# A change to a kernel

A Trainium2 kernel in raw Bass for eight cores. Each change is traced through the code before it is run; then its result is given, and at the end why.

## The inputs

The reference program's inputs, by name, type and shape, before any split over the cores:

~~~text
L0_attn_hidden_states: float32 [8, 256, 128]
L0_attn_W_qkv: float32 [2048, 128]
L0_attn_conv_w: float32 [2048, 1, 4]
L0_attn_W_z: float32 [1024, 128]
L0_attn_W_b: float32 [16, 128]
L0_attn_W_a: float32 [16, 128]
L0_attn_dt_bias: float32 [16]
L0_attn_A_log: float32 [16]
L0_attn_norm_weight: float32 [64]
L0_attn_W_out: float32 [128, 1024]
L0_ffn_Win: float32 [128, 64]
L0_ffn_bin_: float32 [64]
L0_ffn_W1: float32 [64, 16]
L0_ffn_b1: float32 [64, 16]
L0_ffn_W2: float32 [64, 16]
L0_ffn_b2: float32 [64]
L0_ffn_Wout: float32 [64, 128]
L0_ffn_bout: float32 [128]
L1_attn_Wq: float32 [16, 128, 64]
L1_attn_Wk: float32 [16, 128, 64]
L1_attn_Wv: float32 [16, 128, 64]
L1_attn_Wp: float32 [1024, 128]
L1_attn_bp: float32 [128]
L1_attn_rel_table: float32 [33, 16]
L1_ffn_Wg: float32 [128, 8]
L1_ffn_We: float32 [8, 128, 128]
L1_ffn_be: float32 [8, 128]
~~~

## The kernel

This version passes the check below. Parts that the changes do not touch are left out, as marked.

~~~python
from contextlib import ExitStack
import concourse.bass as bass
from concourse import mybir
ALU = mybir.AluOpType
ACT = mybir.ActivationFunctionType
F32 = mybir.dt.float32
AX_X = mybir.AxisListType.X
PART = 128
BANK = 512
TOKENS = 2 * PART
WIDTH = 128
LN_EPS = 1e-5
RMS_EPS = 1e-6
MASKED = -1e30
HEADS, KH, REP, DK, TAPS = 16, 8, 2, 64, 4
KEYS, VALS = KH * DK, HEADS * DK
QT, VT = KEYS // PART, VALS // PART
BLK = 3 * PART
CH = 32
# ... lines 20 to 32 stand in the diff
        self.tiles = [ctx.enter_context(nc.psum_tensor(f"bank{s}", [PART, BANK], F32)) for s in range(8)]
        self.filled_sem = [ctx.enter_context(nc.semaphore(f"bank{s}_filled")) for s in range(8)]
        self.used_sem = [ctx.enter_context(nc.semaphore(f"bank{s}_used")) for s in range(8)]
        self.products, self.finishes, self.place, self.turn = [0] * 8, [0] * 8, {}, 0
    def take(self, name, finishes=1):
        s, self.turn = self.turn, (self.turn + 1) % 8
        assert name not in self.place, name
        before = self.finishes[s]
        self.products[s] += 1
        self.finishes[s] += finishes
        self.place[name] = (s, self.products[s], before, self.finishes[s])
        return self.tiles[s]
    def tile(self, name):
        return self.tiles[self.place[name][0]]
    def filled(self, name):
        return self.filled_sem[self.place[name][0]]
    def used(self, name):
        return self.used_sem[self.place[name][0]]
    def free_at(self, name):
        s, _, before, _ = self.place[name]
        return self.used_sem[s], before
# ... lines 54 to 59 left out
class LayerNorm:
# ... lines 61 to 76 left out
    def run_output(self, dve, g, dst, src):
        dve.wait_ge(self.moments, 2 * g + 2)
        dve.wait_ge(self.roots, 2 * g + 2)
        return self.nc.vector.tensor_scalar(dst, src, self.mv[g][:, 0:1], self.rstd[g][:], ALU.subtract, ALU.mult)
def heads_of(ap, d=DK):
    return ap.rearrange("p (n d) -> p n d", d=d)
def sandwich(nc, ins, out):
    with ExitStack() as ctx:
        def sb(name, shape):
            return ctx.enter_context(nc.sbuf_tensor(name, shape, F32))
        def sem(name):
            return ctx.enter_context(nc.semaphore(name))
        def part_of(whole, at, *shape):
            size = 1
            for n in shape:
                size *= n
            flat_part = whole[:, at:at + size]
            if len(shape) == 1:
                return flat_part
            if len(shape) == 2:
                return flat_part.rearrange("p (a b) -> p a b", b=shape[1])
            return flat_part.rearrange("p (a b c) -> p a b c", b=shape[1], c=shape[2])
        banks = Banks(nc, ctx)
        starts, ones, eps = sb("starts", [PART, BLK]), sb("ones", [1, PART]), sb("eps", [PART, 2])
        ident = starts[:, 0:PART]
        before = sb("before", [PART, EXPERTS, EXPERTS])
        x_res = sb("x_res", [PART, 2, WIDTH])
        small, dt_A = sb("small", [PART, 8 * TAPS + 1]), sb("dt_A", [HEADS, 2])
        wqkv, wz, wba = sb("wqkv", [PART, 2 * KEYS + VALS]), sb("wz", [PART, VALS]), sb("wba", [PART, 2 * HEADS])
# ... lines 106 to 110 left out
        wq, wk, wv = part_of(wqkv, 0, AHEADS * AD), part_of(wqkv, AHEADS * AD, AHEADS * AD), wz
# ... lines 112 to 114 left out
        minus_A = sb("minus_A", [HEADS, 2])
        xn = sb("xn", [PART, 2, WIDTH])
        xnT_pad = sb("xnT_pad", [PART, TAPS - 1 + TOKENS])
        xnT = xnT_pad[:, TAPS - 1:]
        yk_yq = sb("yk_yq", [PART, 8 * TOKENS])
        yk, yq = part_of(yk_yq, 0, 4, TOKENS), part_of(yk_yq, 4 * TOKENS, 4, TOKENS)
        Y_tile = sb("Y_tile", [PART, 2, VALS])
        beta_exp, beta = sb("beta_exp", [PART, 2 * HEADS]), sb("beta", [PART, 2 * HEADS])
        a_row, gate = sb("a_row", [HEADS, TOKENS]), sb("gate", [HEADS, TOKENS])
        rows = sb("rows", [HEADS, BLK + TOKENS])
        chunk_rows, beta_ch = sb("chunk_rows", [PART, 2, CH]), sb("beta_ch", [PART, CH])
# ... lines 126 to 132 stand in the diff
        D, BK = part_of(D_tile, 0, HEADS, BLK), part_of(BK_tile, 0, HEADS, BLK)
        T_tiles, M_tiles = sb("T_tiles", [PART, 4 * HEADS * PART]), sb("M_tiles", [PART, 2 * HEADS * PART])
        TT, TB = ([part_of(T_tiles, (2 * n + g) * HEADS * PART, HEADS, PART) for g in range(2)] for n in range(2))
        wv_taps = part_of(M_tiles, 0, TAPS, VALS)
        MT = [part_of(M_tiles, g * HEADS * PART, HEADS, PART) for g in range(2)]
        V, Z = ([sb(f"{n}{g}", [PART, VALS]) for g in range(2)] for n in ("V", "Z"))
        U = V
        ssq, rms = ([sb(f"{n}{g}", [PART, HEADS]) for g in range(2)] for n in ("ssq", "rms"))
# ... lines 141 to 143 left out
        decay_dram = nc.dram_tensor("decay_dram", [HEADS, BLK], F32)
        chunk_dram = nc.dram_tensor("chunk_dram", [2, 2, HEADS, PART], F32)
        kk_dram = nc.dram_tensor("kk_dram", [2, KH, PART, CH], F32)
        T_dram, TB_dram = (nc.dram_tensor(n, [2, HEADS, NCH, CH, CH], F32) for n in ("T_dram", "TB_dram"))
# ... lines 148 to 150 left out
        hidden = [part_of(T_tiles, (2 + g) * HEADS * PART, TILES, PART) for g in range(2)]
        qT, kT, AV = ([part_of(D_tile, (2 * n + g) * 8 * PART, 8, PART) for g in range(2)] for n in range(3))
        probs = [part_of(yk_yq, i * 2 * TOKENS, 2, TOKENS) for i in range(AHEAD)]
        bias = part_of(BK_tile, 0, AHEADS, TOKENS)
        wp = part_of(BK_tile, AHEADS * TOKENS, AHEADS * AD)
        we = part_of(BK_tile, AHEADS * TOKENS + AHEADS * AD, EXPERTS * WIDTH)
        least = [sb(f"least{i}", [PART, 2]) for i in range(AHEAD)]
        sums, recip = ([sb(f"{n}{g}", [PART, AHEADS]) for g in range(2)] for n in ("sums", "recip"))
        PT = part_of(T_tiles, 0, AHEADS, TOKENS)
        AO, AOT = ([part_of(M_tiles, (2 * n + g) * AHEADS * AD, AHEADS * AD) for g in range(2)] for n in range(2))
# ... lines 161 to 169 left out
        made, zeroed = sem("constants_made"), sem("tiles_zeroed")
        in_x, in_small, in_k, in_q, in_v, in_z, in_out, in_ffn, in_table, in_attn, in_moe, in_bias, in_wp, in_we, in_taps = (
            sem(f"in_{n}") for n in ("x", "small", "k", "q", "v", "z", "out", "ffn", "table", "attn", "moe", "bias", "wp", "we", "taps"))
        normed = sem("normed")
        A_done, gate_steps, softplus, decays = sem("A_done"), sem("gate_steps"), sem("softplus"), sem("decays")
        beta_in, beta_steps = sem("beta_in"), sem("beta_steps")
        tapped, conv, silu = sem("tapped"), sem("conv"), sem("silu")
        v_scaled = sem("v_scaled")
        decay_out, decay_in, scanned = sem("decay_out"), [sem(f"decay_in{i}") for i in range(4)], sem("scanned")
# ... lines 179 to 185 stand in the diff
        gated, squared, summed, rooted, h_ready = (sem(n) for n in ("gated", "squared", "summed", "rooted", "h_ready"))
        res_delta, res_ffn, res_attn, res_moe = (sem(n) for n in ("res_delta", "res_ffn", "res_attn", "res_moe"))
        delta_out = sem("delta_out")
        ffn_prep, w2_scaled, bias_row, f_normed = sem("ffn_prep"), sem("w2_scaled"), sem("bias_row"), sem("f_normed")
        spread, bias_out = sem("table_spread"), sem("bias_out")
        a_normed, scored, exped, recips = sem("a_normed"), sem("scored"), sem("exped"), sem("recips")
        m_normed, gating, m_exped, mixing = sem("m_normed"), sem("gating"), sem("m_exped"), sem("mixing")
        stored = sem("stored")
        def half(h):
            return slice(h * BANK, (h + 1) * BANK)
        def head(n):
            return slice(n * DK, (n + 1) * DK)
        def near_cols(g, c):
            at = 2 * g * PART + c * CH
            return slice(at, at + CH)
        def pair(j):
            first = 4 * (j // 2) + j % 2
            return slice(first, first + 3, 2)
        DIAG = [slice(0, PART), slice(2 * PART, BLK)]
# ... lines 205 to 209 left out
        with nc.Block() as block:
            @block.tensor
            def _(pe):
                pe.wait_ge(made, 3)
                def transposed(name, src, n=1):
                    ps = banks.take(name)
                    pe.wait_ge(*banks.free_at(name))
                    for i in range(n):
                        last = nc.tensor.transpose(ps[:, i * PART:(i + 1) * PART], src[:, i * PART:(i + 1) * PART], ident)
                    last.then_inc(banks.filled(name), 1)
                def project(name, col):
                    ps = banks.take(name)
                    pe.wait_ge(*banks.free_at(name))
# ... lines 223 to 226 left out
                    last.then_inc(banks.filled(name), 1)
                ps = banks.take("xT")
                pe.wait_ge(*banks.free_at("xT"))
# ... lines 230 to 232 left out
                last.then_inc(banks.filled("xT"), 1)
# ... lines 234 to 238 left out
                ps = banks.take("beta")
                pe.wait_ge(*banks.free_at("beta"))
                for g in range(2):
                    last = nc.tensor.matmul(ps[:, g * HEADS:(g + 1) * HEADS], xnT[:, g * PART:(g + 1) * PART],
                                            wba[:, 0:HEADS], start=True, stop=True)
                last.then_inc(banks.filled("beta"), 1)
                ps = banks.take("rows")
                pe.wait_ge(*banks.free_at("rows"))
                nc.tensor.matmul(ps[0:HEADS, 0:TOKENS], wba[:, HEADS:2 * HEADS], xnT[:], start=True, stop=True)
                nc.tensor.matmul(ps[0:HEADS, TOKENS:2 * TOKENS], wba[:, 0:HEADS], xnT[:], start=True, stop=True
                                 ).then_inc(banks.filled("rows"), 1)
# ... lines 250 to 255 left out
                for i in range(4):
                    ps = banks.take(f"near{i}", finishes=4)
                    pe.wait_ge(*banks.free_at(f"near{i}"))
                    if i % 2 == 0:
                        pe.wait_ge(silu, i // 2 + 1)
                    for n in range(2):
                        k = keys(yk, pair(i).start + 2 * n)
                        for g in range(2):
                            at = (2 * n + g) * PART
                            cols = slice(g * PART, (g + 1) * PART)
                            last = nc.tensor.matmul(ps[:, at:at + PART], k[:, cols], k[:, cols], start=True, stop=True)
                    last.then_inc(banks.filled(f"near{i}"), 1)
                def values_in(g, h):
                    ps = banks.take(f"v{g}{h}")
                    pe.wait_ge(*banks.free_at(f"v{g}{h}"))
                    for tap in range(TAPS):
                        if g == 0 and h == 0:
                            pe.wait_ge(v_scaled, tap + 1)
                        at = g * PART + tap
                        last = nc.tensor.matmul(ps[:], xnT_pad[:, at:at + PART], wv_taps[:, tap, half(h)],
                                                start=(tap == 0), stop=(tap == TAPS - 1))
                    last.then_inc(banks.filled(f"v{g}{h}"), 1)
                def gate_z(g, h):
                    ps = banks.take(f"z{g}{h}")
                    pe.wait_ge(*banks.free_at(f"z{g}{h}"))
                    nc.tensor.matmul(ps[:], xnT[:, g * PART:(g + 1) * PART], wz[:, half(h)], start=True, stop=True
                                     ).then_inc(banks.filled(f"z{g}{h}"), 1)
# ... lines 283 to 285 left out
                pe.wait_ge(made, 8)
# ... lines 287 to 290 left out
                pe.wait_ge(*banks.free_at("ffn_bias"))
                nc.tensor.matmul(ps[0:1, 0:WIDTH], b2_col[:], wout_raw[:], start=True, stop=True
                                 ).then_inc(banks.filled("ffn_bias"), 1)
                def products(name, y, kh, parts):
                    ps = banks.take(f"{name}{kh}")
                    pe.wait_ge(*banks.free_at(f"{name}{kh}"))
# ... lines 297 to 301 left out
                    last.then_inc(banks.filled(f"{name}{kh}"), 1)
                for kh in range(KH):
                    products("kk", yk, kh, (0, 1))
                def each_head(name, h, left, right):
                    ps = banks.take(name)
                    pe.wait_ge(*banks.free_at(name))
# ... lines 308 to 310 left out
                    last.then_inc(banks.filled(name), 1)
                def far(g, i):
                    ps = banks.take(f"m{g}{i}")
                    pe.wait_ge(*banks.free_at(f"m{g}{i}"))
# ... lines 315 to 321 left out
                    last.then_inc(banks.filled(f"m{g}{i}"), 1)
# ... lines 323 to 339 left out
                def outputs(g, h):
                    ps = banks.take(f"o{g}{h}")
                    pe.wait_ge(*banks.free_at(f"o{g}{h}"))
# ... lines 343 to 345 left out
                    for n in range(HALF):
                        m = h * HALF + n
                        for j in range(g + 1):
                            at = (g + j) * PART
                            last = nc.tensor.matmul(ps[:, head(n)], BQ[:, m, at:at + PART], U[j][:, head(m)],
                                                    start=(j == 0), stop=(j == g))
                    last.then_inc(banks.filled(f"o{g}{h}"), 1)
# ... lines 353 to 356 left out
                def tail_out(g):
                    ps = banks.take(f"delta{g}")
                    pe.wait_ge(*banks.free_at(f"delta{g}"))
# ... lines 360 to 365 left out
                    last.then_inc(banks.filled(f"delta{g}"), 1)
# ... lines 367 to 400 left out
                def ffn(g):
                    pe.wait_ge(*banks.used_at(f"fT{g}"))
                    for i in range(2):
                        ps = banks.take(f"hid{g}{i}")
                        pe.wait_ge(*banks.free_at(f"hid{g}{i}"))
# ... lines 406 to 409 left out
                        last.then_inc(banks.filled(f"hid{g}{i}"), 1)
                    ps = banks.take(f"ffn{g}")
                    pe.wait_ge(*banks.free_at(f"ffn{g}"))
# ... lines 413 to 420 left out
                    last.then_inc(banks.filled(f"ffn{g}"), 1)
# ... lines 422 to 424 left out
                def attn_in(g):
                    pe.wait_ge(*banks.used_at(f"aT{g}"))
                    pe.wait_ge(in_attn, 16 * 4)
                    for i in range(2):
                        for name, w in (("aq", wq), ("ak", wk)):
                            ps = banks.take(f"{name}{g}{i}")
                            pe.wait_ge(*banks.free_at(f"{name}{g}{i}"))
                            for j in range(4):
                                c = (4 * i + j) * PART
                                last = nc.tensor.matmul(ps[:, j * PART:(j + 1) * PART], w[:, c:c + PART], axT[g][:],
                                                        start=True, stop=True)
                            last.then_inc(banks.filled(f"{name}{g}{i}"), 1)
                    for i in range(2):
                        ps = banks.take(f"av{g}{i}")
                        pe.wait_ge(*banks.free_at(f"av{g}{i}"))
# ... lines 440 to 460 stand in the diff
                        pe.wait_ge(exped, PAIRS * g + j + 1)
                        for e in range(2):
                            for b in range(g + 1):
                                c = slice(b * PART, (b + 1) * PART)
                                last = nc.tensor.transpose(ps[:, e * TOKENS + b * PART:e * TOKENS + (b + 1) * PART],
                                                           probs[j % AHEAD][:, e, c], ident)
                        last.then_inc(banks.filled(f"P{g}{j}"), 1)
                    def values(h):
                        ps = banks.take(f"pv{g}{h}")
                        pe.wait_ge(*banks.free_at(f"pv{g}{h}"))
                        for b in range(g + 1):
                            pe.wait_ge(*banks.used_at(f"av{b}{h}"))
                        for n in range(8):
                            m = 8 * h + n
                            if n % 4 < 2:
                                pe.wait_ge(*banks.used_at(f"P{g}{2 * (m // 4) + m % 2}"))
                            for b in range(g + 1):
                                last = nc.tensor.matmul(ps[:, head(n)], PT[:, m, b * PART:(b + 1) * PART],
# ... lines 479 to 491 stand in the diff
                        if j == 4:
                            if g == 1:
                                moe_experts(0)
                            values(0)
                    if g == 1:
                        moe_gates(0)
                    values(1)
                    if g == 1:
                        moe_shift(0)
                def attn_out(g):
# ... lines 502 to 505 left out
                    ps = banks.take(f"attn{g}")
                    pe.wait_ge(*banks.free_at(f"attn{g}"))
                    nc.tensor.matmul(ps[:, 0:WIDTH], ones[:], bp_row[:], start=True, stop=False)
                    for c in range(8):
                        if c % 4 == 0:
                            pe.wait_ge(*banks.used_at(f"oT{g}{c // 4}"))
                        at = slice(c * PART, (c + 1) * PART)
                        last = nc.tensor.matmul(ps[:, 0:WIDTH], AOT[g][:, at], wp[:, at], start=False, stop=(c == 7))
                    last.then_inc(banks.filled(f"attn{g}"), 1)
# ... lines 515 to 517 left out
                def moe_logits(g):
                    pe.wait_ge(in_moe, 32)
                    pe.wait_ge(*banks.used_at(f"mT{g}"))
                    ps = banks.take(f"logits{g}")
                    pe.wait_ge(*banks.free_at(f"logits{g}"))
                    nc.tensor.matmul(ps[:, 0:EXPERTS], mxT[g][:], wg[:], start=True, stop=True
                                     ).then_inc(banks.filled(f"logits{g}"), 1)
                def moe_experts(g):
                    pe.wait_ge(in_we, 16)
                    for i in range(2):
                        ps = banks.take(f"e{g}{i}")
                        pe.wait_ge(*banks.free_at(f"e{g}{i}"))
                        nc.tensor.matmul(ps[:], mxT[g][:], we[:, half(i)], start=True, stop=True
                                         ).then_inc(banks.filled(f"e{g}{i}"), 1)
# ... lines 532 to 534 left out
                def moe_gates(g):
                    ps = banks.take(f"gT{g}")
                    pe.wait_ge(*banks.free_at(f"gT{g}"))
                    pe.wait_ge(gating, GATING * (g + 1))
                    nc.tensor.matmul(ps[0:EXPERTS, 0:PART], gates[g][:], ident, start=True, stop=True
                                     ).then_inc(banks.filled(f"gT{g}"), 1)
                def moe_shift(g):
                    ps = banks.take(f"be{g}")
                    pe.wait_ge(*banks.free_at(f"be{g}"))
                    pe.wait_ge(*banks.used_at(f"gT{g}"))
                    nc.tensor.matmul(ps[:, 0:WIDTH], gatesT[g][:], be_rows[:], start=True, stop=True
                                     ).then_inc(banks.filled(f"be{g}"), 1)
# ... lines 547 to 557 left out
            def _(sp):
# ... lines 559 to 565 left out
                sp.dma_start(wv_taps.rearrange("p t c -> p (t c)"), ins["v_taps"].rearrange("t c -> (t c)").unsqueeze(0)
                             .to_broadcast([PART, TAPS * VALS])).then_inc(in_taps, 16)
# ... lines 568 to 573 left out
                for i, at in enumerate((0, BLK)):
                    sp.dma_start(chunk_dram[i].rearrange("g h n -> h g n"),
                                 rows[:, at:at + TOKENS].rearrange("h (g n) -> h g n", g=2)).then_inc(chunk_out, 16)
                sp.dma_start(decay_dram[:], rows[:, 0:BLK]).then_inc(decay_out, 16)
                sp.wait_ge(chunk_out, 32)
                for i in range(2):
                    sp.dma_start(chunk_rows[:, i, :], chunk_dram[i].rearrange("g h (c n) -> (g h c) n", n=CH)
                                 ).then_inc(chunk_in[i], 16)
                def spread_decays(i):
                    at = slice(4 * i, 4 * i + 4)
                    sp.dma_start(D[:, at, :], decay_dram[at, :].unsqueeze(0).to_broadcast([PART, 4, BLK])
                                 ).then_inc(decay_in[i], 16)
# ... lines 586 to 591 left out
                for g in range(2):
                    for r in range(REP):
                        at = (g * REP + r) * CH
                        sp.dma_start(B_ch[at:at + CH, :, :], kk_dram[g].rearrange("k (c j) i -> (k c) j i", j=CH)
# ... lines 596 to 607 left out
                sp.wait_ge(TB_made, 1)
                sp.dma_start(TB_dram[:].rearrange("g h c j i -> (g h c) j i"), TB_ch[:]).then_inc(TB_out, 16)
                sp.dma_start(T_dram[:].rearrange("g h c j i -> (g h c) j i"), T_ch[:]).then_inc(T_out, 16)
                sp.wait_ge(TB_out, 16)
                def spread_chunks(dst, src, g, arrived):
                    for c in range(NCH):
                        at = slice(c * CH, (c + 1) * CH)
                        sp.dma_start(dst[g][at, :, at], src[g, :, c].rearrange("h j i -> j h i")).then_inc(arrived[g], 16)
# ... lines 616 to 621 left out
                sp.dma_start(by_distance_dram[:], by_distance[:].unsqueeze(1).to_broadcast([AHEADS, PART, SPAN])
# ... lines 623 to 637 left out
            def _(pool):
# ... lines 639 to 641 left out
                nc.gpsimd.memset(starts[:], 0.0).then_inc(made, 1)
                pool.wait_ge(made, 1)
                for at in (0, 2 * PART):
                    nc.gpsimd.affine_select(starts[:, at:at + PART], starts[:, at:at + PART], pattern=[[-1, PART]],
                                            compare_op=ALU.not_equal, fill=1.0, base=0, channel_multiplier=1
                                            ).then_inc(made, 1)
                nc.gpsimd.memset(rows[:, PART * 2:PART * 2 + 1], 0.0).then_inc(made, 1)
                nc.gpsimd.memset(eye_chunk[:], 0.0).then_inc(made, 1)
                nc.gpsimd.memset(decay_ch[:], 0.0).then_inc(made, 1)
                pool.wait_ge(made, 6)
                nc.gpsimd.affine_select(eye_chunk[:], eye_chunk[:], pattern=[[1, CH], [-1, CH]],
                                        compare_op=ALU.not_equal, fill=1.0, base=0, channel_multiplier=0).then_inc(made, 1)
                pool.wait_ge(made, 7)
                nc.gpsimd.memset(xnT_pad[:, 0:TAPS - 1], 0.0).then_inc(made, 1)
                nc.gpsimd.tensor_copy(T_ch[:], eye_chunk[:]).then_inc(made, 1)
                pool.wait_ge(in_v, 16)
                pool.wait_ge(in_taps, 16)
                for tap in range(TAPS):
                    if tap == 1:
                        pool.wait_ge(gate_steps, 5)
# ... lines 662 to 683 stand in the diff
                    for c in range(NCH):
                        nc.gpsimd.memset(BK[c * CH:(c + 1) * CH, :, near_cols(g, c)], 0.0).then_inc(near_zeroed, 1)
                unscale, first = float(AD) ** 0.5, TOKENS - 1 - MAX_REL
                nc.gpsimd.memset(by_distance[:, TOKENS:SPAN], MASKED * unscale).then_inc(spread, 1)
                pool.wait_ge(in_table, 16)
                nc.gpsimd.tensor_scalar(by_distance[:, first:TOKENS], table[:], unscale, None, ALU.mult).then_inc(spread, 1)
                nc.gpsimd.tensor_scalar(by_distance[:, 0:first], table[:, 0:1].to_broadcast([AHEADS, first]), unscale,
                                        None, ALU.mult).then_inc(spread, 1)
                pool.wait_ge(near_zeroed, 2 * NCH)
                pool.wait_ge(in_ffn, 16 * 6)
                nc.gpsimd.tensor_tensor(w2_out[:], w2_out[:], ffn_cols[:, 2, :].unsqueeze(2)
                                        .to_broadcast([PART, TILES, WIDTH]), ALU.mult).then_inc(w2_scaled, 1)
                pool.wait_ge(w2_scaled, 1)
                nc.gpsimd.memset(before[:], 1.0).then_inc(made, 1)
                pool.wait_ge(made, 10)
                nc.gpsimd.affine_select(before[:], before[:], pattern=[[1, EXPERTS], [-1, EXPERTS]],
                                        compare_op=ALU.is_gt, fill=0.0, base=0, channel_multiplier=0).then_inc(made, 1)
            @block.scalar
            def _(act):
                act.preload_act_table_set("natural_log_exp_and_others")
                act.wait_ge(made, 1)
# ... lines 705 to 728 left out
                nc.scalar.activation(beta_exp[:], banks.tile("beta")[:, 0:2 * HEADS], ACT.Exp, scale=-1.0
# ... lines 730 to 733 left out
                nc.scalar.activation(a_row[:], ps[0:HEADS, 0:TOKENS], ACT.Identity, bias=dt_A[:, 0:1]).then_inc(gate_steps, 1)
# ... lines 735 to 746 left out
                nc.scalar.activation(rows[:, BLK:], ps[0:HEADS, TOKENS:2 * TOKENS], ACT.Exp, scale=-1.0
# ... lines 748 to 752 left out
                act.wait_ge(made, 4)
# ... lines 754 to 756 left out
                def keep_near(i, c):
                    act.wait_ge(*banks.filled_at(f"near{i}"))
                    at = slice(c * CH, (c + 1) * CH)
                    src = banks.tile(f"near{i}")[at, :].rearrange("p (n g i) -> p g n i", n=2, g=2)[:, :, :, at]
                    nc.scalar.activation(kk_near[at, :, pair(i), :], src, ACT.Copy).then_inc(banks.used(f"near{i}"), 1)
# ... lines 762 to 769 left out
                act.wait_ge(made, 6)
                nc.scalar.activation(decay_ch[:, :, 1:CH], chunk_rows[:, 0, 1:CH].unsqueeze(1)
                                     .to_broadcast([PART, CH, CH - 1]), ACT.Copy).then_inc(decay_spread, 1)
# ... lines 773 to 790 left out
                act.wait_ge(made, 3)
                for t in TB + TT:
                    nc.scalar.activation(t[:], ident.unsqueeze(1).to_broadcast([PART, HEADS, PART]), ACT.Copy, scale=0.0
# ... lines 794 to 805 left out
                def roots(g):
                    for h in range(2):
                        act.wait_ge(summed, 2 * g + h + 1)
                        at = slice(h * HALF, (h + 1) * HALF)
                        nc.scalar.activation(rms[g][:, at], ssq[g][:, at], ACT.Ln, bias=eps[:, 1:2]).then_inc(rooted, 1)
                        act.wait_ge(rooted, 4 * g + 2 * h + 1)
                        nc.scalar.activation(rms[g][:, at], rms[g][:, at], ACT.Exp, scale=-0.5).then_inc(rooted, 1)
# ... lines 813 to 838 left out
                def attn_in(g):
                    for i in range(2):
                        evacuate(f"aq{g}{i}", four(qT[g][:, 4 * i:4 * i + 4, :]))
                    evacuate(f"av{g}1", four(AV[g][:, 4:8, :]))
                def scores(g):
                    def exps(j):
                        act.wait_ge(scored, PAIRS * g + j + 1)
                        for e in range(2):
                            piece = probs[j % AHEAD][:, e, 0:(g + 1) * PART]
                            last = nc.scalar.activation(piece, piece, ACT.Exp, scale=-1.0, bias=least[j % AHEAD][:, e:e + 1],
                                                        accum_out=sums[g][:, pair(j).start + 2 * e:pair(j).start + 2 * e + 1])
                        last.then_inc(exped, 1)
                    def keep(j):
                        act.wait_ge(*banks.filled_at(f"P{g}{j}"))
                        cols = slice(0, (g + 1) * PART)
                        nc.scalar.activation(PT[:, pair(j), cols], banks.tile(f"P{g}{j}")[:]
                                             .rearrange("p (e n) -> p e n", e=2)[:, :, cols], ACT.Copy
                                             ).then_inc(banks.used(f"P{g}{j}"), 1)
                    if g == 1:
                        act.wait_ge(*banks.filled_at("pv01"))
                    for j in range(AHEAD - 1):
                        exps(j)
                    for j in range(PAIRS):
                        if j + AHEAD - 1 < PAIRS:
                            exps(j + AHEAD - 1)
                        if g == 1 and j == 0:
                            moe_pre(0)
# ... lines 866 to 872 stand in the diff
                def attn_out(g):
                    evacuate(f"oT{g}0", AOT[g][:, half(0)])
                    if g == 1:
                        moe_out(0)
                    evacuate(f"oT{g}1", AOT[g][:, half(1)])
                def attn_add(g):
                    norm_ao.run_root(act, g)
                def moe_pre(g):
                    norm_m.run_root(act, g)
# ... lines 882 to 906 left out
            def _(dve):
# ... lines 908 to 913 left out
                def convolve(name, n, y, j0, tile):
                    dve.wait_ge(tapped, n)
                    ps = banks.tile(name)
                    for back_by in range(1, TAPS):
                        for j in range(2):
# ... lines 919 to 922 left out
                            last = nc.vector.scalar_tensor_tensor(
                                dst, ps[:, j * TOKENS:(j + 1) * TOKENS - back_by], small[:, tap:tap + 1], dst, ALU.mult, ALU.add)
# ... lines 925 to 931 left out
                nc.vector.tensor_scalar(beta_exp[:], beta_exp[:], 1.0, None, ALU.add).then_inc(beta_steps, 1)
                dve.wait_ge(beta_steps, 1)
                nc.vector.reciprocal(beta[:], beta_exp[:]).then_inc(beta_steps, 1)
                def keep_near(i):
                    dve.wait_ge(*banks.filled_at(f"near{i}"))
                    for c in (0, 2):
                        at = slice(c * CH, (c + 1) * CH)
                        src = banks.tile(f"near{i}")[at, :].rearrange("p (n g i) -> p g n i", n=2, g=2)[:, :, :, at]
                        nc.vector.tensor_copy(kk_near[at, :, pair(i), :], src).then_inc(banks.used(f"near{i}"), 1)
# ... lines 941 to 945 left out
                nc.vector.tensor_scalar(beta_ch[:], chunk_rows[:, 1, :], 1.0, None, ALU.add).then_inc(beta_steps, 1)
                dve.wait_ge(beta_steps, 3)
                nc.vector.reciprocal(beta_ch[:], beta_ch[:]).then_inc(beta_steps, 1)
                dve.wait_ge(made, 7)
                def flat(t):
                    return t[:].rearrange("p j i -> p (j i)")
                over_i = beta_ch[:].unsqueeze(2).to_broadcast([PART, CH, CH])
                dve.wait_ge(decay_spread, 1)
                nc.vector.tensor_tensor_scan(flat(D_ch), flat(decay_ch), flat(eye_chunk), 0.0, ALU.mult, ALU.add
                                             ).then_inc(chunk_steps, 1)
                dve.wait_ge(beta_steps, 4)
                dve.wait_ge(chunk_steps, 1)
                nc.vector.tensor_tensor(D_ch[:], D_ch[:], over_i, ALU.mult).then_inc(chunk_steps, 1)
# ... lines 959 to 973 stand in the diff
                        dve.wait_ge(dve_solve, n)
                    nc.vector.tensor_tensor(part, B_ch[:, r, r + 1:CH].unsqueeze(1).to_broadcast(size),
                                            T_ch[:, 0:size[1], r].unsqueeze(2).to_broadcast(size), ALU.mult
                                            ).then_inc(dve_solve, 1)
                    n += 1
                    dve.wait_ge(dve_solve, n)
# ... lines 980 to 987 stand in the diff
                dve.wait_ge(*banks.used_at("ffn_bias"))
                dve.sem_inc(bias_row)
                def decayed(dst, name, kh, cols):
                    dve.wait_ge(scanned, KH + kh + 1)
                    dve.wait_ge(*banks.filled_at(f"{name}{kh}"))
                    size = [PART, REP, cols.stop - cols.start]
                    both = slice(kh, kh + KH + 1, KH)
                    return nc.vector.tensor_tensor(dst[:, both, cols], banks.tile(f"{name}{kh}")[:, cols].unsqueeze(1)
                                                   .to_broadcast(size), D[:, both, cols], ALU.mult)
                for kh in range(KH):
                    decayed(BK, "kk", kh, DIAG[0]).then_inc(beta_steps, 1)
                for kh in range(KH):
                    decayed(BK, "kk", kh, slice(PART, BLK)).then_inc(beta_steps, 1)
                    dve.wait_ge(beta_steps, 4 + KH + kh + 1)
                    dve.sem_inc(banks.used(f"kk{kh}"))
                def subtract(dst, src, name, h):
                    dve.wait_ge(*banks.filled_at(name))
                    nc.vector.tensor_tensor(dst[:, half(h)], src[:, half(h)], banks.tile(name)[:], ALU.subtract
                                            ).then_inc(banks.used(name), 1)
                def round_of(g, r, h):
                    dve.wait_ge(*banks.used_at(f"v{g}{h}"))
                    subtract(Y[g], V[g], f"y{g}{r}{h}", h)
                def solved(g, h):
                    name = f"u{g}{h}"
                    dve.wait_ge(*banks.filled_at(name))
                    at = g * HEADS + h * HALF
                    nc.vector.tensor_tensor(heads_of(U[g][:, half(h)]), heads_of(banks.tile(name)[:]),
                                            beta[:, at:at + HALF].unsqueeze(2).to_broadcast([PART, HALF, DK]), ALU.mult
                                            ).then_inc(banks.used(name), 1)
                def queries(kh):
                    decayed(BQ, "kq", kh, slice(0, BLK)).then_inc(banks.used(f"kq{kh}"), 1)
                def outputs(g):
                    for h in range(2):
# ... lines 1021 to 1023 left out
                        nc.vector.scalar_tensor_tensor(Z[g][:, half(h)], banks.tile(name)[:], float(DK) ** -0.5,
                                                       Z[g][:, half(h)], ALU.mult, ALU.mult).then_inc(banks.used(name), 1)
                        dve.wait_ge(*banks.used_at(name))
                        dve.sem_inc(gated)
                def sum_squares(g):
                    for h in range(2):
                        dve.wait_ge(squared, 2 * g + h + 1)
                        nc.vector.tensor_reduce(ssq[g][:, h * HALF:(h + 1) * HALF], heads_of(SQ[g][:, half(h)]), AX_X,
                                                ALU.add).then_inc(summed, 1)
                def scale_heads(g):
                    for h in range(2):
                        dve.wait_ge(rooted, 4 * g + 2 * h + 2)
                        at = slice(h * HALF, (h + 1) * HALF)
                        nc.vector.tensor_tensor(heads_of(Z[g][:, half(h)]), heads_of(Z[g][:, half(h)]),
                                                rms[g][:, at].unsqueeze(2).to_broadcast([PART, HALF, DK]), ALU.mult
                                                ).then_inc(h_ready, 1)
                def add_norm(norm, g, name, res):
# ... lines 1041 to 1045 left out
                    nc.vector.tensor_tensor(x_res[:, g, :], x_res[:, g, :], delta[g][:], ALU.add).then_inc(res, 1)
# ... lines 1047 to 1057 left out
                for h in range(2):
                    dve.wait_ge(*banks.used_at(f"v1{h}"))
                    subtract(V[1], V[1], f"b{h}", h)
# ... lines 1061 to 1081 left out
                nc.vector.tensor_tensor(ffn_shift[:], ffn_cols[:, 3, :], ffn_cols[:, 0, :], ALU.mult).then_inc(ffn_prep, 1)
                dve.wait_ge(ffn_prep, 1)
                nc.vector.tensor_tensor(ffn_shift[:], ffn_shift[:], ffn_cols[:, 1, :], ALU.add).then_inc(ffn_prep, 1)
# ... lines 1085 to 1098 left out
                def attn_in(g):
                    for i in range(2):
                        keep(f"ak{g}{i}", kT[g][:, 4 * i:4 * i + 4, :])
                    keep(f"av{g}0", AV[g][:, 0:4, :])
                def scores(g):
                    dve.wait_ge(in_bias, 16)
                    cols = (g + 1) * PART
                    def finish(j):
                        name = f"s{g}{j}"
                        dve.wait_ge(*banks.filled_at(name))
                        if j >= AHEAD:
                            dve.wait_ge(*banks.filled_at(f"P{g}{j - AHEAD}"))
                        elif g == 1:
                            dve.wait_ge(*banks.filled_at(f"P0{PAIRS - 1}"))
                        for e in range(2):
                            last = nc.vector.tensor_tensor_reduce(
                                probs[j % AHEAD][:, e, 0:cols], banks.tile(name)[:, e * TOKENS:e * TOKENS + cols],
                                bias[:, pair(j).start + 2 * e, TOKENS - cols:TOKENS], -float(AD) ** -0.5, -MASKED, ALU.add, ALU.min,
                                least[j % AHEAD][:, e:e + 1])
# ... lines 1118 to 1120 left out
                    def normalise(h):
                        dve.wait_ge(exped, PAIRS * g + 4 * h + 4)
                        heads = slice(8 * h, 8 * h + 8)
                        nc.vector.reciprocal(recip[g][:, heads], sums[g][:, heads]).then_inc(recips, 1)
                        name = f"pv{g}{h}"
                        dve.wait_ge(recips, 2 * g + h + 1)
                        dve.wait_ge(*banks.filled_at(name))
                        nc.vector.tensor_tensor(heads_of(AO[g][:, half(h)]), heads_of(banks.tile(name)[:]),
                                                recip[g][:, heads].unsqueeze(2).to_broadcast([PART, 8, AD]), ALU.mult
# ... lines 1130 to 1136 stand in the diff
                        if g == 1 and j == 5:
                            moe_probs(0)
                        if g == 1 and j == 6:
                            moe_ranks(0)
                    if g == 1:
                        moe_mix(0, 0)
                    normalise(0)
                    if g == 1:
                        moe_mix(0, 1)
# ... lines 1146 to 1159 left out
                def moe_top(g):
# ... lines 1161 to 1163 left out
                    nc.vector.tensor_scalar(prob[g][:], logits, row_max[g][:], None, ALU.subtract
                                            ).then_inc(banks.used(f"logits{g}"), 1)
                def moe_probs(g):
                    dve.wait_ge(m_exped, g + 1)
                    step(nc.vector.tensor_reduce(row_sum[g][:], prob[g][:], AX_X, ALU.add))
                    step(nc.vector.reciprocal(row_sum[g][:], row_sum[g][:]))
                    step(nc.vector.tensor_scalar(prob[g][:], prob[g][:], row_sum[g][:], None, ALU.mult))
                def moe_ranks(g):
                    square = [PART, EXPERTS, EXPERTS]
                    mine, other = prob[g][:].unsqueeze(2).to_broadcast(square), prob[g][:].unsqueeze(1).to_broadcast(square)
                    step(nc.vector.tensor_tensor(equal[g][:], other, mine, ALU.is_equal))
                    dve.wait_ge(made, 11)
                    step(nc.vector.tensor_tensor(equal[g][:], equal[g][:], before[:], ALU.mult))
                    step(nc.vector.tensor_tensor(above[g][:], other, mine, ALU.is_gt))
                    step(nc.vector.tensor_tensor(above[g][:], above[g][:], equal[g][:], ALU.add))
                    step(nc.vector.tensor_reduce(rank[g][:], above[g][:], AX_X, ALU.add))
                    step(nc.vector.scalar_tensor_tensor(chosen[g][:], rank[g][:], float(TOP), prob[g][:], ALU.is_lt, ALU.mult))
                    step(nc.vector.tensor_reduce(row_sum[g][:], chosen[g][:], AX_X, ALU.add))
                    step(nc.vector.reciprocal(row_sum[g][:], row_sum[g][:]))
                    step(nc.vector.tensor_scalar(gates[g][:], chosen[g][:], row_sum[g][:], None, ALU.mult))
                def moe_mix(g, i):
                    done = 8 * g
                    dve.wait_ge(*banks.filled_at(f"e{g}{i}"))
                    for e in range(4 * i, 4 * i + 4):
                        expert = banks.tile(f"e{g}{i}")[:, (e % 4) * WIDTH:(e % 4 + 1) * WIDTH]
                        dst, share = mixed[g][e % 2][:], gates[g][:, e:e + 1]
                        if e < 2:
                            last = nc.vector.tensor_scalar(dst, expert, share, None, ALU.mult)
                        else:
                            dve.wait_ge(mixing, done + e - 1)
                            last = nc.vector.scalar_tensor_tensor(dst, expert, share, dst, ALU.mult, ALU.add)
# ... lines 1195 to 1197 left out
                def moe_out(g):
                    dve.wait_ge(*banks.filled_at(f"be{g}"))
                    total = mixed[g][0]
                    nc.vector.tensor_tensor(total[:], total[:], banks.tile(f"be{g}")[:, 0:WIDTH], ALU.add
                                            ).then_inc(banks.used(f"be{g}"), 1)
                    dve.wait_ge(*banks.used_at(f"be{g}"))
                    nc.vector.tensor_tensor(total[:], total[:], mixed[g][1][:], ALU.add).then_inc(delta_out, 1)
# ... lines 1205 to 1208 left out
                    nc.vector.tensor_tensor(x_res[:, g, :], x_res[:, g, :], delta[g][:], ALU.add).then_inc(res_moe, 1)
# ... lines 1210 to 1221 left out
def laid_out(np, a):
# ... lines 1223 to 1228 left out
    v_rows = by_rep(wqkv[2 * KEYS:].reshape(HEADS, -1)).reshape(VALS, WIDTH)
    conv = a[pre + "conv_w"].reshape(-1, TAPS)
    taps = conv[:2 * KEYS].reshape(8, PART, TAPS).transpose(1, 0, 2).reshape(PART, 8 * TAPS)
    v_taps = by_rep(conv[2 * KEYS:].reshape(HEADS, -1)).reshape(VALS, TAPS).T
    norm = np.tile(a[pre + "norm_weight"], 2)[:, None]
    W_b, W_a = by_rep(a[pre + "W_b"]), by_rep(a[pre + "W_a"])
    W_z = by_rep(a[pre + "W_z"].reshape(HEADS, -1)).reshape(VALS, WIDTH)
# ... lines 1236 to 1271 left out
~~~

## The check

Each version is built for the chip and then run in the instruction-level simulator with its race detector on. The run must end, and the outputs must be finite and agree with the reference within bounds. A version can fail by a data race, a semaphore race, a deadlock, NaN or inf, wrong values, a read of memory that it has not written, or a refusal by the build. The simulator fills memory that was never written with NaN and refuses most reads of bytes that still belong to an earlier tile. The race detector takes semaphore waits and drains, with what follows from them, as order. Queue order serves between TensorE's matmuls and transposes, except in the row-tile case below; on another engine it does not order a compute instruction's write after an earlier compute instruction's read, whatever the distance. It also counts as data races, when nothing orders them, two engines on one PSUM bank and 32-partition quadrant, reads included; two matmuls from different row tiles of one tiling mode into one bank and quadrant; and two Pool instructions in which different Q7 cores both read or both write the same 16 partitions, the cores being counted from each operand's start partition. A wait on an engine's compute instruction covers its earlier compute instructions. Most reads of SBUF or PSUM bytes last written under another tensor's name are refused, padding included.

## Change 1, to the kernel above

~~~diff
--- before.py
+++ after.py
@@ -20,13 +20,12 @@
 NCH = PART // CH
 ROUNDS = NCH - 1
 HALF = HEADS // 2
-DVE_COLS = 5
 MIDS, INNER = 64, 16
 TILES = MIDS * INNER // PART
 AHEADS, AD, MAX_REL = 16, 64, 16
 PAIRS = AHEADS // 2
 SPAN = TOKENS + PART
-AHEAD = 3
+AHEAD = 4
 EXPERTS, TOP = 8, 2
 class Banks:
     def __init__(self, nc, ctx):
@@ -126,7 +125,7 @@
         chunk_tiles = sb("chunk_tiles", [PART, HEADS * BLK])
         eye_chunk, T_ch, decay_ch, D_ch, B_ch = (part_of(chunk_tiles, n * CH * CH, CH, CH) for n in range(5))
         TB_ch = decay_ch
-        prod_dve, prod_pool = (part_of(chunk_tiles, 5 * CH * CH + n * CH * CH // 4, CH * CH // 4) for n in range(2))
+        prod_dve = part_of(chunk_tiles, 5 * CH * CH, CH * CH // 2)
         kk_near = part_of(chunk_tiles, 5 * CH * CH + CH * CH // 2, 2, KH, CH)
         BQ = part_of(chunk_tiles, 0, HEADS, BLK)
         D_tile, BK_tile = sb("D", [PART, HEADS * BLK]), sb("BK", [PART, HEADS * BLK])
@@ -179,7 +178,7 @@
         chunk_out, chunk_in = sem("chunk_out"), [sem(f"chunk_in{i}") for i in range(2)]
         decay_spread, chunk_steps = sem("decay_spread"), sem("chunk_steps")
         near, kk_out, kk_in = sem("kk_near_done"), sem("kk_out"), sem("kk_in")
-        B_made, dve_solve, pool_solve, TB_made = sem("B_made"), sem("dve_solve"), sem("pool_solve"), sem("TB_made")
+        B_made, dve_solve, TB_made = sem("B_made"), sem("dve_solve"), sem("TB_made")
         T_out, TB_out = sem("T_out"), sem("TB_out")
         TB_in, TT_in = ([sem(f"{n}_in{g}") for g in range(2)] for n in ("TB", "TT"))
         near_zeroed, scaled = sem("near_zeroed"), sem("wout_scaled")
@@ -440,21 +439,25 @@
                         nc.tensor.matmul(ps[:], axT[g][:], wv[:, half(i)], start=True, stop=True
                                          ).then_inc(banks.filled(f"av{g}{i}"), 1)
                 def scores(g):
-                    def score(j):
+                    def score_two(j):
                         if j % 4 == 0:
                             for b in range(g + 1):
                                 pe.wait_ge(*banks.used_at(f"ak{b}{j // 4}"))
                             pe.wait_ge(*banks.used_at(f"aq{g}{j // 4}"))
-                        ps = banks.take(f"s{g}{j}")
-                        pe.wait_ge(*banks.free_at(f"s{g}{j}"))
+                        for i in (j, j + 1):
+                            banks.take(f"s{g}{i}")
+                        for i in (j, j + 1):
+                            pe.wait_ge(*banks.free_at(f"s{g}{i}"))
                         for e in range(2):
-                            tile, r = divmod(pair(j).start + 2 * e, 2)
-                            at = slice(r * AD, (r + 1) * AD)
                             for b in range(g + 1):
                                 c = e * TOKENS + b * PART
-                                last = nc.tensor.matmul(ps[:, c:c + PART], qT[g][at, tile, :], kT[b][at, tile, :],
-                                                        start=True, stop=True)
-                        last.then_inc(banks.filled(f"s{g}{j}"), 1)
+                                for i in (j, j + 1):
+                                    tile, r = divmod(pair(i).start + 2 * e, 2)
+                                    at = slice(r * AD, (r + 1) * AD)
+                                    last = nc.tensor.matmul(banks.tile(f"s{g}{i}")[:, c:c + PART], qT[g][at, tile, :],
+                                                            kT[b][at, tile, :], start=True, stop=True)
+                                    if e == 1 and b == g:
+                                        last.then_inc(banks.filled(f"s{g}{i}"), 1)
                     def turn(j):
                         ps = banks.take(f"P{g}{j}")
                         pe.wait_ge(*banks.free_at(f"P{g}{j}"))
@@ -479,13 +482,14 @@
                                                         AV[b][:].rearrange("p j n -> p (j n)")[:, head(m)],
                                                         start=(b == 0), stop=(b == g))
                         last.then_inc(banks.filled(f"pv{g}{h}"), 1)
-                    for j in range(AHEAD):
-                        score(j)
-                    for j in range(PAIRS):
+                    for j in range(0, AHEAD, 2):
+                        score_two(j)
+                    for j in range(0, PAIRS, 2):
                         turn(j)
+                        turn(j + 1)
                         if j + AHEAD < PAIRS:
-                            score(j + AHEAD)
-                        if g == 1 and j == 1:
+                            score_two(j + AHEAD)
+                        if g == 1 and j == 0:
                             moe_norm(0)
                         if g == 1 and j == 2:
                             moe_logits(0)
@@ -662,22 +666,6 @@
                         nc.gpsimd.tensor_tensor(gate[:], gate[:], a_row[:], ALU.add).then_inc(softplus, 1)
                     nc.gpsimd.tensor_tensor(wv_taps[:, tap, :], wv_taps[:, tap, :], wqkv[:, 2 * KEYS:], ALU.mult
                                             ).then_inc(v_scaled, 1)
-                pool.wait_ge(made, 9)
-                pool.wait_ge(B_made, 1)
-                n = 0
-                for r in range(DVE_COLS, CH - 1):
-                    size = [PART, r + 1 - DVE_COLS, CH - 1 - r]
-                    part = prod_pool[:, 0:size[1] * size[2]].rearrange("p (j i) -> p j i", j=size[1])
-                    below = T_ch[:, DVE_COLS:r + 1, r + 1:CH]
-                    if n:
-                        pool.wait_ge(pool_solve, n)
-                    nc.gpsimd.tensor_tensor(part, B_ch[:, r, r + 1:CH].unsqueeze(1).to_broadcast(size),
-                                            T_ch[:, DVE_COLS:r + 1, r].unsqueeze(2).to_broadcast(size), ALU.mult
-                                            ).then_inc(pool_solve, 1)
-                    n += 1
-                    pool.wait_ge(pool_solve, n)
-                    nc.gpsimd.tensor_tensor(below, below, part, ALU.subtract).then_inc(pool_solve, 1)
-                    n += 1
                 for g in range(2):
                     for kh in range(KH):
                         pool.wait_ge(beta_steps, 4 + (kh + 1 if g == 0 else KH + kh + 1))
@@ -866,7 +854,7 @@
                         keep(j)
                         if g == 1 and j == 1:
                             moe_norm(0)
-                        if g == 1 and j == 3:
+                        if g == 1 and j == 2:
                             moe_exp(0)
                     if g == 1:
                         moe_gates(0)
@@ -959,15 +947,11 @@
                 dve.wait_ge(kk_in, 64)
                 dve.wait_ge(chunk_steps, 2)
                 nc.vector.tensor_tensor(B_ch[:], B_ch[:], D_ch[:], ALU.mult).then_inc(B_made, 1)
-                for n in range(HEADS):
-                    dve.wait_ge(decay_in[n // 4], 16)
-                    nc.vector.tensor_tensor_scan(D[:, n, :], D[:, n, :], starts[:], 0.0, ALU.mult, ALU.add
-                                                 ).then_inc(scanned, 1)
                 dve.wait_ge(B_made, 1)
                 dve.wait_ge(made, 9)
                 n = 0
                 for r in range(CH - 1):
-                    size = [PART, min(r + 1, DVE_COLS), CH - 1 - r]
+                    size = [PART, r + 1, CH - 1 - r]
                     part = prod_dve[:, 0:size[1] * size[2]].rearrange("p (j i) -> p j i", j=size[1])
                     below = T_ch[:, 0:size[1], r + 1:CH]
                     if n:
@@ -980,8 +964,11 @@
                     nc.vector.tensor_tensor(below, below, part, ALU.subtract).then_inc(dve_solve, 1)
                     n += 1
                 dve.wait_ge(dve_solve, n)
-                dve.wait_ge(pool_solve, 2 * (CH - 1 - DVE_COLS))
                 nc.vector.tensor_tensor(TB_ch[:], T_ch[:].rearrange("p j i -> p i j"), over_i, ALU.mult).then_inc(TB_made, 1)
+                for n in range(HEADS):
+                    dve.wait_ge(decay_in[n // 4], 16)
+                    nc.vector.tensor_tensor_scan(D[:, n, :], D[:, n, :], starts[:], 0.0, ALU.mult, ALU.add
+                                                 ).then_inc(scanned, 1)
                 dve.wait_ge(*banks.filled_at("ffn_bias"))
                 nc.vector.tensor_tensor(out_bias[:], banks.tile("ffn_bias")[0:1, 0:WIDTH], bout_row[:], ALU.add
                                         ).then_inc(banks.used("ffn_bias"), 1)
@@ -1130,7 +1117,7 @@
                                                 ).then_inc(banks.used(name), 1)
                     for j in range(PAIRS):
                         finish(j)
-                        if g == 1 and j == 2:
+                        if g == 1 and j == 3:
                             moe_pre(0)
                         if g == 1 and j == 4:
                             moe_top(0)
~~~

### Trace

1. Hunks in order.
- `DVE_COLS` goes and `AHEAD` becomes 4. This touches `probs`, `least` and the DVE and ScalarE score loops.
- `prod_pool` goes and `prod_dve` becomes 512 elements of `chunk_tiles`.
- The semaphore `pool_solve` goes.
- `score` becomes `score_two`: two banks taken together, matmuls alternating between them.
- The PE loop steps by 2; `moe_norm(0)` moves to `j == 0`.
- The Pool solve goes, with its waits on `made` 9, `B_made` 1 and `pool_solve`.
- ScalarE `moe_exp(0)` moves to `j == 2`.
- The DVE scans of `D` move behind the solve, which now takes all columns; the wait on `pool_solve` goes.
- DVE `moe_pre(0)` moves to `j == 3`.

2. Does the fourth `probs` fit? `probs[3]` starts at 3*512 = 1536 and ends at 2048; `yk_yq` has 8*256 = 2048 columns. It fits exactly, under the same tensor name. The new bytes are tiles 2 and 3 of `yq`. Their PE readers are the `kq` products. `queries(kh)` on DVE waits `filled_at(kq...)` before reading those banks. The last such wait precedes `finish(3)` on the same engine, so the new write is ordered after those matmuls, and through them after the writers of `yq`. Left-out lines could place another alias there; none is printed. `least` grows by one [128, 2] tensor, which is small.

3. Reuse of `probs` and `least` at distance 4. For g=0, `finish(4)` waits the filled mark of `P00`, whose transposes read `probs[0]` after `exped` 1, so the exps that read `least[0]` are done too. `finish(7)` waits `P03`. For g=1, `finish(0..3)` wait `P07`, which covers the earlier PE work. ScalarE's `exps(j)` follows `scored`. The indices agree on DVE, ScalarE and PE, all using `j % AHEAD`.

4. `score_two(0)`: `pair(0).start` = 0, so heads 0 and 2, tiles 0 and 1, r=0, partitions 0..63. `pair(1)`: heads 1 and 3, tiles 0 and 1, r=1, partitions 64..127. For j=6, `pair(6).start` = 12 and `pair(7).start` = 13, tiles 6 and 7, covered by the `ak{b}1` and `aq{g}1` waits made at j=4. Do two row tiles now meet in one bank? The matmuls alternate row tiles, but `banks.tile(f"s{g}{i}")` gives i and i+1 consecutive slots. Each bank sees one row tile only. The next user of a bank waits `free_at`, so it follows DVE's read. Contraction over 64 partitions starting at 64 is a legal row position. Each bank's increment sits on its own last matmul (`e == 1 and b == g`), in its own row tile, so even without order between row tiles the mark covers that bank. One increment per take matches `products`.

5. Bank ring for g=0, numbered from `s00`: s0..s3 = 0..3, P0 P1 = 4,5, s4 s5 = 6,7, P2 P3 = 8,9, s6 s7 = 10,11, P4 P5 = 12,13, pv0 = 14, P6 P7 = 15,16, pv1 = 17. ScalarE runs e0 e1 e2 e3 k0 e4 k1 e5 k2 e6 k3 e7 k4 to k7. P2 needs s0 read; s6 needs s2 read; P4 needs k0 and e4; P5 needs k1 and e5; pv0 needs s4 read and k0..k3. k3 follows e6, which needs `finish(6)`: s6 filled and P2 filled, both issued before P4. P7 needs k2 and e7, and e7 needs s7 and P3. No wait points backward.

6. Ring for g=1, taking the left-out `moe_norm(0)` as one bank, mT: s0..s3 = 0..3, P0 P1 = 4,5, s4 s5 = 6,7, mT = 8, P2 P3 = 9,10, s6 s7 = 11,12, logits = 13, P4 P5 = 14,15, e0 e1 = 16,17, pv0 = 18, P6 P7 = 19,20, gT = 21, pv1 = 22, be = 23.
Does the moved norm block? ScalarE does e0..e3 and then `moe_pre(0)`. DVE does `finish(0..3)` and then `moe_pre(0)`. e3 needs only `finish(3)`, now ahead of the norm, so the root and the output can meet. At the old position, after `finish(2)`, a DVE wait for the root would have faced e3 waiting for `finish(3)`; the move matters.

7. Do logits and exps close a loop? DVE: finish4, `moe_top`, finish5, `moe_probs`, finish6. `moe_top` needs logits. PE reaches logits after P3 (e3), s6 (slot of s3), s7 (slot of P0, k0), and its own slot of P1 (k1); it also needs mT evacuated. ScalarE does k0 e4 k1 `moe_norm(0)` before e5. e4 needs finish4, which needs s4 and P0 and precedes `moe_top`. So logits fill. Then finish5, e5, k2, `moe_exp(0)`; `moe_probs` waits `m_exped` 1 and passes; then finish6, e6. With `moe_exp` left at j=3, e6 would have stood before it; the hunk at `j == 2` breaks that cycle.

8. Rest of g=1: P4 needs s4 read and e4; P5 needs finish5 and e5; expert bank 17 needs k2; pv0 needs k3, after e6; P6 needs finish6 and e6; P7 needs finish7 and e7, after `moe_ranks`, whose `made` 11 comes from Pool and depends on none of these banks. gT needs `moe_top`'s read and the gating steps. pv1 needs k4..k7, before ScalarE's `moe_gates`. be needs gT used. All forward. The number of banks in `moe_norm` is an assumption, since its lines are left out. With two banks logits would sit in the slot of s4, which finish4 frees, and s7 in that of P1, freed by k1; this also holds.

9. Solve. The largest product is (r+1)*(31-r) at r=15: 16*16 = 256, within 512; `prod_dve` covers 5120..5631 and `kk_near` starts at 5632. r=0: size [128,1,31], n=0, no wait; product, n=1, wait 1, subtract, n=2. r=1 waits 2. r=30: [128,31,1], ending at n=62, and `dve.wait_ge(dve_solve, n)` precedes `TB_ch`. The row range 0:r+1 covers every column Pool had. `made` 9 orders Pool's copy into `T_ch`. `TB_ch` overwrites `decay_ch`, whose reader the scan was waited through `chunk_steps` 1.

10. Do consumers lose order? SP waits `TB_made` 1 and then copies `TB_ch` and `T_ch`; the one DVE mark covers both. `TB_made` no longer implies the scans, but `decayed` waits `scanned` KH+kh+1: at kh=0, value 9, covering heads 0 and 8; at kh=7, 16. The scans wait `decay_in`, sent by SP; the printed SP lines put those before the wait on `TB_made`, and that mark comes earlier on DVE anyway. Pool's next wait is `beta_steps` 5 or more, raised by DVE after solve and scans, so it is stronger than the removed waits. No printed line still names `pool_solve`, `prod_pool` or `DVE_COLS`.

11. Weighing. No fault appears. The riskiest new access is the DVE write to `probs[3]` over the second half of `yq`, closed by the filled waits in `queries`; next is the logits and `m_exped` ordering, closed by `if g == 1 and j == 2` on ScalarE. What remains is in left-out lines: other aliases of `yk_yq` and the bodies of the mixture steps. The forecast is a pass.

Verdict before the run: it passes the check (chance of passing: 86 in 100).

### Result

The version passed the check. It also gave the right result on a Trainium2 chip.

## Why change 1 passed

A near version deadlocked:

~~~text
DeadlockException: Deadlock detected!
simulate(): machine quiescent with 18 timeline(s) still parked — deadlock:
  Core 0: DVE waits for ACT, ACT waits for DVE.
  Core 0: DVE is stuck at I-2072 (TensorScalarPtr, kernel.py:79): n_moe_roots (Sem129) is 0 and must be >= 2. ACT I-1413 (Activation, kernel.py:73) would add 1, but comes 2 
~~~

From that version to this one:

~~~diff
--- before.py
+++ after.py
@@ -855,5 +855,5 @@
                         if g == 1 and j == 1:
                             moe_norm(0)
-                        if g == 1 and j == 3:
+                        if g == 1 and j == 2:
                             moe_exp(0)
                     if g == 1:
@@ -1118,5 +1118,5 @@
                     for j in range(PAIRS):
                         finish(j)
-                        if g == 1 and j == 2:
+                        if g == 1 and j == 3:
                             moe_pre(0)
                         if g == 1 and j == 4:
~~~

The pass could most easily have broken at the deeper look-ahead. With `AHEAD = 4`, ScalarE runs `exps(0)` to `exps(3)` before `moe_pre(0)`, and `exps(3)` waits until `scored` covers `finish(3)`. DVE therefore has to pass `finish(3)` before it waits for the norm's roots, and `if g == 1 and j == 3:` before DVE's `moe_pre(0)` ensures that.

The near version kept `j == 2`. DVE then stood in `run_output` at `dve.wait_ge(self.roots, 2 * g + 2)`, which is the message's "n_moe_roots (Sem129) is 0 and must be >= 2". ACT had not yet reached its incrementing activation, which stands in its queue behind `exps(3)`; `exps(3)` waits for `finish(3)`, queued on DVE after that wait. The message as printed names both engines but not ACT's own wait, which is read from the code.

The other differing line prevents a second cycle. At `j == 3`, ScalarE would issue `exps(6)` before `moe_exp(0)`; `exps(6)` needs `finish(6)`, and DVE reaches that only after `moe_probs(0)`, which waits `m_exped`. That cycle alone was not run.

With `AHEAD = 3` the old positions held: only the exps up to `exps(2)` preceded `moe_pre(0)`, and only those up to `exps(5)` preceded `moe_exp(0)`. The deciding rule, waits met in each engine's program order, follows from the code.

The trace in hindsight. The forecast was right. Step 6 decided it: it named the old position of `moe_pre(0)` as a circular wait between DVE and `exps(3)`, which is the near version's deadlock. Step 7 found the second cycle through `exps(6)` and `moe_probs(0)`. No step that the forecast rests on is false. Step 10 says that the printed SP lines put the decay loads before the wait on `TB_made`, but only the definition of `spread_decays` is printed, not its calls; its conclusion does not need that order. Steps 6 to 8 assumed one bank for the left-out `moe_norm(0)`; step 8 said so and also tried two. Step 2 could not exclude other aliases of `yk_yq` in left-out lines. The pass settles both doubts for the check. The message confirms step 6; step 7's second cycle has no run of its own.

To carry over. When a look-ahead constant grows, list each engine's queue again around work inserted at fixed loop indices, and check that no inserted wait stands before the step that the other engine needs first.
